# A change to a kernel

A Trainium2 kernel in raw Bass. Each change is traced through the code before it is run; then its result is given, and at the end why.

## The inputs

From the reference program:

~~~python
kernel_name = 'mk_hybrid_d1_jaxref_r8_90fca9'
~~~

The reference program's inputs, by name, type and shape:

~~~text
L0_attn_a_x: float32 [4, 1024, 128]
L0_attn_a_omega_proj_w: float32 [2016, 128]
L0_attn_a_omega_proj_b: float32 [2016]
L0_attn_a_omega_out_w: float32 [128, 64]
L0_attn_a_omega_out_b: float32 [128]
L0_attn_a_vq_proj_in_w: float32 [64, 128]
L0_attn_a_vq_proj_in_b: float32 [64]
L0_attn_a_vq_proj_out_w: float32 [128, 64]
L0_attn_a_vq_proj_out_b: float32 [128]
L0_attn_a_codebook: float32 [32, 64]
L0_attn_a_omega_mix: float32 []
L0_attn_a_vq_mix: float32 []
L0_attn_a_norm_w: float32 [128]
L0_attn_b_Wq: float32 [16, 8, 128]
L0_attn_b_bq: float32 [16, 8]
L0_attn_b_Wk: float32 [16, 8, 128]
L0_attn_b_bk: float32 [16, 8]
L0_attn_b_Wv: float32 [16, 8, 128]
L0_attn_b_bv: float32 [16, 8]
L0_attn_b_Wo: float32 [128, 128]
L0_attn_b_bo: float32 [128]
L0_ffn_router_w: float32 [8, 128]
L0_ffn_w1: float32 [8, 128, 256]
L0_ffn_w2: float32 [8, 256, 128]
~~~

## The kernel

This version passes the check below. Parts that the changes do not touch are left out, as marked.

~~~python
from contextlib import ExitStack
import concourse.bass as bass
from concourse import mybir
ALU = mybir.AluOpType
ACT = mybir.ActivationFunctionType
AX = mybir.AxisListType
F32 = mybir.dt.float32
F32R = mybir.dt.float32r
I32 = mybir.dt.int32
U32 = mybir.dt.uint32
SP, PE = mybir.EngineType.SP, mybir.EngineType.PE
P = 128
B, L, D = 4, 1024, 128
TPB = L // P
BLK = 512
NBLK = B * L // BLK
TPK = BLK // P
LNA = 4
# ... lines 19 to 23 left out
H, DH = 16, 8
HG = 4
NG = H // HG
RB = 32
STEPS = 2 * TPB
# ... lines 29 to 32 left out
C_ID, C_NMQ, C_NMK, C_IOTA, C_ONE, C_END = 0, 128, 129, 130, 162, 163
# ... lines 34 to 44 left out
RT = (2 * L + E * (P - 1)) // P
TG = 4
RGROUPS = -(-RT // TG)
PAIRS = -(-RT // 2)
GROUPS = B * NG
# ... lines 50 to 67 stand in the diff
        return "route", b - 1, kk // 10
    if g == 3 and b < B - 1 and kk in (6, 10):
# ... lines 70 to 73 left out
def max_task(s):
    G, kk = divmod(s, STEPS)
# ... lines 76 to 89 left out
def bank_order():
    AR, DR = {}, {}
# ... lines 92 to 103 left out
def hybrid_layer(nc, a, out):
    AR, DR = bank_order()
    ctx = ExitStack()
    with ctx:
        def sb(name, shape, dt=F32):
            return ctx.enter_context(nc.sbuf_tensor(name, shape, dt))
        def ps(name, shape, dt=F32):
            return ctx.enter_context(nc.psum_tensor(name, shape, dt))
        def sem(name):
            return ctx.enter_context(nc.semaphore(name))
# ... lines 114 to 118 left out
        K = sb("K", [P, NG, L], F32R)
        Q = sb("Q", [P, NG, L], F32R)
        PB = sb("PB", [P, 3, HG, BLK])
# ... lines 122 to 138 stand in the diff
        ones = sb("ones", [P, P])
        ones_r = sb("ones_r", [P, P], F32R)
        crow_r = sb("crow_r", [P, B * D], F32R)
        hb = sb("hb", [P, TPK, D])
# ... lines 143 to 149 stand in the diff
        w_om = SC[:]
        ob = SC[:, 0:1024].rearrange("p (t c) -> p t c", c=P)
# ... lines 152 to 154 left out
        qf = SC[:, 3072:4096].rearrange("p (u n) -> p u n", u=2)
# ... lines 156 to 162 left out
        pbf = PB[:].rearrange("p a j n -> p (a j n)")
        hTs = VH[:, 0:1024].rearrange("p (u n) -> p u n", u=2)
# ... lines 165 to 171 stand in the diff
        first_rows, later_rows = (hbs[:, b:b + 2].rearrange("p a i d -> p (a i d)") for b in (0, 2))
        lines_back = [v.rearrange("p (k i d) -> p k i d", k=2, d=D)
                      for v in (first_rows, SC[:, 0:2048], later_rows, first_rows)]
        hfe = hbs[:, B - 1].rearrange("p i d -> p (i d)")
# ... lines 176 to 181 stand in the diff
        ve = sb("ve", [P, LNA * TPK])
        rs = sb("rs", [P, LNA * TPK])
# ... lines 184 to 220 left out
        mxc = sb("mxc", [P, TPK, HG])
        mxr = sb("mxr", [P, TPK, HG])
# ... lines 223 to 263 left out
        misc = ps("misc", [P, BLK])
        act_banks = (six[:, 0, :], six[:, 1, :], misc[:])
        S = {n: sem(n) for n in (
            "x0_loaded", "x1_loaded", "x2_loaded", "x3_loaded", "cst_loaded", "w1_loaded", "w2_loaded",
            "wom_loaded", "vq_loaded", "attw_loaded", "wqk_loaded", "ub_loaded",
            "dve_step", "h_ready", "shift_ready", "h_scaled", "bias_loaded", "bias_turned",  "lnt_done", "ht_ready", "hlo_ready",
            "wqk_split", "pool_zeroed", "fills_done",
# ... lines 271 to 273 left out
            "cbb_ready", "a2_done", "a2_sq", "t_ready", "x1_ready",
            "empty_ready", "emptied0", "emptied1", "emptied2", "emptied3", "tri_ready", "tri_step", "rows_ready", "rows_turned", "rows_stored",
            "lgs_done", "d2_ready", "ed2_ready", "both_ready", "rank_done", "dest_ready", "tw_ready",
            "sent0", "sent1", "sent2", "sent3", "line0", "line1", "line2", "line3", "line4", "line5",
            "lines_turned", "lines_stored", "hidp_done", "rlp_done", "unitp_turned", "sqp_done", "yp_done", "yg_stored",
# ... lines 279 to 285 stand in the diff
        x_loaded = [G_(f"x{b}_loaded") for b in range(B)]
        block = ctx.enter_context(nc.Block())
        def norm_count(n):
            return NBLK // 2 + n + 1
        def ln_count(kind, n):
            return sum(LN_BLOCKS[:kind]) + n + 1
        def low_count(kind, n):
            return sum(LN_BLOCKS[1:kind]) + n + 1
# ... lines 294 to 318 left out
        def act_taken(*key):
            return G_("act_taken"), AR[key] + 1
# ... lines 321 to 335 left out
        def wait_kept(engine, f, b):
            for k in range(3):
                engine.wait_ge(G_(f"kept{k}"), 16 * RGROUPS // 3 * (sparse_index(f, b) + 1))
# ... lines 339 to 348 left out
        def _(sp):
            xv = a["x"].rearrange("b (p i) d -> p b (i d)", p=P)
            for b in range(B):
                sp.dma_start(x[:, b * L:(b + 1) * L], xv[:, b, :]).then_inc(x_loaded[b], 16)
                if b == 0:
                    sp.dma_start(cst[:], a["cst"]).then_inc(G_("cst_loaded"), 16)
            sp.dma_start(w_om, a["w_om"]).then_inc(G_("wom_loaded"), 16)
            for dst, src in ((Wout, a["woutT"]), (wpi, a["wpiT"]), (wpo, a["wpoT"]), (code, a["cb"]),
                             (row[0:1, 0, :], a["bpo"]), (row[0:1, 1, :], a["bout"]), (row[0:1, 2, :], a["bo"]),
                             (bpc[:], a["bpi"].rearrange("a n -> n a")), (bpb, a["bpi"].broadcast_to([B, VD])),
                             (mix, a["mix"].broadcast_to([P, 1])), (vqm, a["vqm"].broadcast_to([P, 1])),
                             (nwb[:], a["nw"].broadcast_to([P, D])), (bvc[:], a["bv"].rearrange("a n -> n a"))):
                sp.dma_start(dst, src).then_inc(G_("vq_loaded"), 16)
# ... lines 362 to 370 stand in the diff
                             empty.rearrange("p (o d) -> p o d", o=1).broadcast_to([P, RT, D])
                             ).then_inc(G_(f"emptied{b}"), 16)
            sp.wait_ge(G_("empty_ready"), 1)
            empty_lines(0)
            for hv in range(2):
                sp.wait_ge(G_("par_taken"), 4 * (hv + 1))
                for b in range(B):
                    sp.dma_start(Ub[hv * 32:(hv + 1) * 32, b, :],
                                 par_buf[hv][b:b + 1, :].rearrange("o (i j) -> o i j", j=OD)
                                 ).then_inc(G_("ub_loaded"), 16)
            sp.wait_ge(G_("ub_loaded"), 32 * B)
            sp.dma_start(w1s[:].rearrange("p (e h) -> p e h", e=E),
                         a["w1"].rearrange("e d h -> d e h")).then_inc(G_("w1_loaded"), 16)
# ... lines 384 to 389 stand in the diff
                if n >= 2:
                    sp.wait_ge(G_("lines_turned"), RGROUPS * (n - 1))
                for g in range(RGROUPS):
                    if n:
                        sp.wait_ge(G_(f"line{g}"), 16 * n)
                    if f and b == 0 and g == 0:
                        sp.wait_ge(G_("act_filled"), AR["exp", STEP1 - STEPS - 1, HG - 1] + 1)
                    if f and b == 0 and g == 4:
                        sp.wait_ge(G_("act_filled"), len(AR))
                    t = slice(TG * g, min(RT, TG * (g + 1)))
                    sp.dma_start(lines_in[b][:, t, :], xs[b].rearrange("(r p) d -> p r d", p=P)[:, t, :]
                                 ).then_inc(G_(f"line{g}"), 16)
            def keep_lines(f, b, g):
                n = RGROUPS * sparse_index(f, b) + g
                sp.wait_ge(G_("yg_stored"), n + 1)
                t = slice(TG * g, min(RT, TG * (g + 1)))
                sp.dma_start(yd[b].rearrange("(r p) d -> p r d", p=P)[:, t, :],
# ... lines 407 to 409 left out
            def store(b, u):
                sp.dma_start(ov[:, ds(b, 1), u, :], x[:, ds(b * L + u * BLK, BLK)]
                             .rearrange("p (o n) -> p o n", o=1)).then_inc(G_("out_stored"), 16)
            for f in range(2):
                load_lines(f, 0)
                for m in range(RGROUPS * B):
                    if m % RGROUPS == RGROUPS - 3 and m // RGROUPS + 1 < B:
# ... lines 417 to 423 stand in the diff
                    store(b, u)
            sp.wait_ge(G_("out_stored"), 16 * NBLK)
        @block.gpsimd
        def _(pl):
            pl.memset(ones[:], 1.0).then_inc(G_("fills_done"), 1)
            pl.memset(empty, 0.0).then_inc(G_("empty_ready"), 1)
            pl.wait_ge(G_("fills_done"), 1)
            pl.tensor_copy(ones_r[:], ones[:]).then_inc(G_("fills_done"), 1)
# ... lines 432 to 454 left out
            def fetch(f, b, i):
                for k in range(2):
                    pl.indirect_dma_start(lines_back[b][:, k, i, :], None, yd[b],
                                          bass.IndirectOffsetOnAxis(ap=dest[:, b, k, i:i + 1], axis=0)
                                          ).then_inc(G_(f"back{b}{i // TPK}"), 16)
# ... lines 460 to 473 left out
            def low_part(kind, n):
                pl.wait_ge(*h_copied(kind, n))
                pl.tensor_tensor(hTl[:, ds((n % 4) * BLK, BLK)], hf_block(n), hTh[:, ds((n % 4) * BLK, BLK)]
                                 .bitcast(F32), ALU.subtract).then_inc(G_("hlo_ready"), 1)
            def hf_block(n):
                return VH[:, ds(1024 + (n % 2) * BLK, BLK)]
            def early_rows(f, b):
                pl.wait_ge(G_("scale_ready"), 1)
                for c in range(TPB):
                    ins = pl.tensor_scalar(hbs[:, b, c, :], x[:, b * L + c * D:b * L + (c + 1) * D],
# ... lines 484 to 494 stand in the diff
            for n in range(6, NBLK):
                residual_add(n)
            send(0, 1)
            pl.wait_ge(G_("wqk_split"), 4)
            pl.memset(Vg[:], 0.0).then_inc(G_("pool_zeroed"), 1)
            pl.wait_ge(G_("pool_zeroed"), 1)
            pl.memset(Vg[:, :, :, :, DH:DH + 1], 1.0).then_inc(G_("pool_zeroed"), 1)
# ... lines 502 to 505 left out
            for i in range(TPK):
                fetch(0, 1, i)
            def norm_block(n):
                pl.wait_ge(G_("stats_known"), n // 2)
                pl.wait_ge(*h_turned(2, n - 1))
                for i in range(TPK):
                    c = n * TPK + i
                    ins = pl.tensor_scalar(hb[:, i, :], x[:, ds(n * BLK + i * D, D)], mv2[:, c, 0:1], rs2[:, c:c + 1],
                                           ALU.subtract, ALU.mult)
                ins.then_inc(G_("h_ready"), 1)
            def bias_block(n):
                pl.wait_ge(G_("h_ready"), norm_count(n))
                xb = x[:, ds(n * BLK, BLK)].rearrange("p (t c) -> p t c", c=D)
                pl.tensor_tensor(xb, xb, cbb[:].rearrange("p (o c) -> p o c", o=1).broadcast_to([P, TPK, D]),
                                 ALU.add).then_inc(G_("x_biased"), 1)
# ... lines 521 to 537 stand in the diff
            def mix_results(b, u, k):
                pl.wait_ge(G_(f"back{b}{u}"), 16 * TPB)
# ... lines 540 to 542 left out
                xh = x[:, ds(b * L + u * BLK, BLK)].rearrange("p (i d) -> p i d", d=D)
                mixing(pl.tensor_tensor(y, y, pw[:, b, k, half].rearrange("p (i o) -> p i o", o=1)
                                        .broadcast_to([P, TPK, D]), ALU.mult))
# ... lines 546 to 550 left out
            def minus_max(G, half):
                pl.wait_ge(G_("mx_merged"), 2 * G + half + 1)
# ... lines 553 to 561 stand in the diff
                pl.tensor_tensor(qh, turned[:], qh.bitcast(F32), ALU.add).then_inc(G_("q_shifted"), 1)
            early = Chain(pl, G_("early_step"))
# ... lines 564 to 567 left out
            def early_places(b):
                pl.wait_ge(G_("tiles_ready"), b + 1)
                early(pl.tensor_tensor(upsum[:], tilesf[:].rearrange("p (o e) -> p o e", o=1).broadcast_to([P, E, E]),
# ... lines 571 to 586 left out
                early(pl.tensor_tensor(passed[:], iota[0:1, 0:RT].rearrange("p (r o) -> p r o", o=1)
                                       .broadcast_to([1, RT, E]), ends[0:1].rearrange("p (o e) -> p o e", o=1)
                                       .broadcast_to([1, RT, E]), ALU.subtract))
# ... lines 590 to 595 left out
                pl.tensor_copy(tw[:, b, 0:RT], tef[:]).then_inc(G_("places_early"), 1)
            def mix_block(i):
# ... lines 598 to 614 stand in the diff
            for i in range(4):
# ... lines 616 to 623 stand in the diff
                    group_values(g + 1)
                minus_max(G, 1)
                if G == 0:
                    for i in range(4, 6):
                        fetch(0, 3, i)
                elif G < 4:
# ... lines 630 to 642 stand in the diff
                    minus_max(G + 1, 0)
                if g < 2 and b < B - 1:
                    low_part(2, 2 * b + 2 + g)
                    bias_block(2 * b + 2 + g)
                if g == NG - 1 and b < B - 1:
# ... lines 648 to 655 stand in the diff
                    for i in range(6, TPB):
                        fetch(0, 3, i)
                    pl.wait_ge(G_("cbb_ready"), 1)
# ... lines 659 to 664 left out
                if G == GROUPS - 1:
# ... lines 666 to 673 left out
        def _(act):
            def ht_out(kind, n, guard=None):
                act.wait_ge(*h_turned(kind, n))
# ... lines 677 to 679 left out
                bank = act_banks[AR["ln", kind, n] % ACT_BANKS] if ring else misc[:]
                act.activation(VH[:, ds(1024 + (n % 2) * BLK, BLK)], bank, ACT.Copy)
                act.activation(hTh[:, ds((n % 4) * BLK, BLK)], bank, ACT.Copy
                               ).then_inc(G_("act_taken" if ring else "ht_ready"), 1)
            def first_norm(n):
# ... lines 685 to 687 left out
                scale = rs if n >= LNA else rs2
                for i in range(TPK):
                    c = n * TPK + i
                    at = n % LNA * TPK + i
                    ins = act.activation(hbA[:, n % LNA, i, :], x[:, c * D:(c + 1) * D], ACT.Identity,
                                         bias=nms[:, c:c + 1], scale=scale[:, at:at + 1])
# ... lines 694 to 703 left out
            for c in range(8):
                act.wait_ge(G_("par_done"), c + 1)
                act.activation(par_buf[c // 4][0:B, (c % 4) * BLK:(c % 4 + 1) * BLK], big[0:B, c % 4, :], ACT.Copy
                               ).then_inc(G_("par_taken"), 1)
            def square_sums(n):
                act.wait_ge(G_("a2_done"), n + 1)
                if n:
                    act.wait_ge(G_("a2_sq"), n)
                for i in range(TPK):
# ... lines 713 to 732 stand in the diff
                act.wait_ge(G_("rows_turned"), 2 * beside_index(f, b) + u + 1)
                if f or b:
                    act.wait_ge(G_("lgs_done"), beside_index(f, b))
                act.activation(hfs[:, u * BLK:(u + 1) * BLK], rows_bank(f, b), ACT.Copy).then_inc(G_("rows_stored"), 1)
# ... lines 737 to 739 left out
            def lines_out(f, b, g):
                n = RGROUPS * sparse_index(f, b) + g
                act.wait_ge(G_("lines_turned"), n + 1)
# ... lines 743 to 745 left out
                act.activation(hTs[:, n % 2, 0:w], line_bank[:, 0:w], ACT.Copy).then_inc(G_("lines_stored"), 1)
            def result_out(f, b, g):
# ... lines 748 to 752 left out
                act.activation(ys[:, n % 3, 0:w], result_bank(n)[:, 0:w], ACT.Copy).then_inc(G_("yg_stored"), 1)
# ... lines 754 to 760 left out
            def experts(f):
                lines_out(f, 0, 0)
                for s in range(PAIRS * B):
                    b, q = divmod(s, PAIRS)
                    if q % 2 == 0 and s + 2 < PAIRS * B:
                        lines_out(f, *divmod(s // 2 + 1, RGROUPS))
                    square_pair(f, b, q)
                    if s % 2 and s >= 3:
                        result_out(f, *divmod((s - 3) // 2, RGROUPS))
# ... lines 770 to 773 left out
                            second_weight(f, route)
                    if f and s in (1, 3):
# ... lines 776 to 788 stand in the diff
                for u in range(2):
                    rows_out(0, 0, u)
                square_sums(NBLK - 1)
                second_weight(0, 0)
# ... lines 793 to 801 stand in the diff
                    rows_out(1, kk // 9 + 1, (7, 8, 10, 11).index(kk) % 2)
                elif kk == 13:
                    second_weight(1, 1)
            def attention_end(e):
                if e in (2, 3):
                    act.wait_ge(G_("obt_done"), e - 1)
                    act.activation(oT2[:, (e - 2) * BLK:(e - 1) * BLK], misc[:], ACT.Copy).then_inc(G_("obt_stored"), 1)
            def taken_bank(*key):
                act.wait_ge(G_("act_filled"), AR[key] + 1)
                return act_banks[AR[key] % ACT_BANKS]
            experts_begin()
            experts(0)
            def side_task(s):
# ... lines 815 to 817 left out
                if task[0] == "v":
                    if task[1] >= 2 and task[1] % 2 == 0:
                        act.wait_ge(G_("vg_ready"), 2 * task[1])
                    act.activation(Vst[:, (task[1] % 2) * BLK:(task[1] % 2 + 1) * BLK], taken_bank(*task), ACT.Copy
                                   ).then_inc(G_("act_taken"), 1)
                elif task[0] == "proj":
                    proj_out(*task[1:])
                elif task[0] == "route":
                    act.activation(hfe[:, task[2] * BLK:(task[2] + 1) * BLK], taken_bank(*task), ACT.Copy
                                   ).then_inc(G_("act_taken"), 1)
                elif task[0] == "turn":
                    if 2 * task[1] + task[2]:
                        act.wait_ge(G_("q_shifted"), 2 * task[1] + task[2])
                    act.activation(turned[:], taken_bank(*task), ACT.Copy).then_inc(G_("act_taken"), 1)
                elif task[0] == "rows":
                    act.activation(oT2[:, task[2] * BLK:(task[2] + 1) * BLK], taken_bank(*task), ACT.Copy
                                   ).then_inc(G_("act_taken"), 1)
                else:
                    ht_out(2, task[2], lo_free(2, task[2]))
            def acc_out(i):
# ... lines 838 to 840 left out
                act.activation(accS, acc[:], ACT.Copy).then_inc(G_("acc_stored"), 1)
            for s in range(STEP0, STEP1):
# ... lines 843 to 846 left out
                for j in range(HG if s >= 0 else 0):
# ... lines 848 to 852 left out
                    act.activation(PB[:, s % 3, j, :], scores, ACT.Exp).then_inc(G_("act_taken"), 1)
# ... lines 854 to 862 left out
        def _(dve):
# ... lines 864 to 898 left out
            def ln_norm(kind, n):
                if n:
                    dve.wait_ge(*h_turned(kind, n - 1))
# ... lines 902 to 906 left out
            for n in range(0, NBLK, LNA):
                for b in range(n // 2, (n + LNA) // 2):
                    dve.wait_ge(x_loaded[b], 16)
                mean, scale = (mv, rs) if n else (mv2, rs2)
# ... lines 911 to 938 left out
            dve.tensor_scalar(hm[:], hm[:], 1.0 / L, None, ALU.mult).then_inc(G_("hm_ready"), 1)
# ... lines 940 to 976 left out
            dve.tensor_tensor(Nn[:], misc[0:OD, 0:B * OD].rearrange("p (b j) -> p b j", b=B), Nn[:],
                              ALU.subtract).then_inc(G_("nn_ready"), 1)
# ... lines 979 to 1048 left out
            def largest_two():
# ... lines 1050 to 1052 left out
                dve.tensor_tensor(d2[:], m8b[:, :, 1], m8b[:, :, 0], ALU.subtract).then_inc(G_("d2_ready"), 1)
# ... lines 1054 to 1139 left out
            def rows(f, b):
# ... lines 1141 to 1222 left out
            def attention_end(e):
                if e == 0:
                    dve.wait_ge(G_("ot_done"), 1)
                    normalise(8 * B - 1, misc[:]).then_inc(G_("o_normed"), 1)
                elif e in (3, 4):
                    dve.wait_ge(G_("wo_done"), e - 2)
                    add_output(B - 1, e - 3, misc[:]).then_inc(G_("x_added"), 1)
# ... lines 1230 to 1232 left out
            def maxima(s, i):
                t, th = divmod((s + AHEAD) % STEPS, 2)
                dst = mxp[:, th, t, 0:HG:HG - 1] if i else mxp[:, th, t, 1:HG - 1]
                dve.reduce_max(dst, taken_slot("max", s, i).rearrange("p (a n) -> p a n", a=2),
                               AX.X).then_inc(G_("max_taken"), 1)
            def merge_maxima(s, half):
                n = 2 * ((s + AHEAD) // STEPS) + half
                dve.wait_ge(*max_taken("max", s, 1))
                if n:
                    dve.wait_ge(G_("mx_ready"), n)
                tq = slice(TPK * half, TPK * (half + 1))
                dve.tensor_tensor(mxc[:], mxp[:, 0, tq], mxp[:, 1, tq], ALU.max).then_inc(G_("mx_merged"), 1)
            def normalise(i, turned):
# ... lines 1246 to 1248 left out
                dst = ob[:, TPK * u:TPK * (u + 1), HG * DH * g:HG * DH * (g + 1)]
# ... lines 1250 to 1338 left out
        def _(pe):
# ... lines 1340 to 1395 left out
            pe.wait_ge(G_("fills_done"), 2)
# ... lines 1397 to 1419 left out
            def three(dst, wh, wl, hoff, width=BLK):
                hh, hl = hTh[:, ds(hoff, width)], hTl[:, ds(hoff, width)]
                pe.matmul(dst, wh, hh, start=True, stop=False)
                pe.matmul(dst, wl, hh, start=False, stop=False)
                return pe.matmul(dst, wh, hl, start=False, stop=True)
# ... lines 1425 to 1468 left out
            def turn_lines(f, b, g):
# ... lines 1470 to 1476 left out
                ins.then_inc(G_("lines_turned"), 1)
# ... lines 1478 to 1511 left out
            def experts(f):
# ... lines 1513 to 1515 left out
                for s in range(PAIRS * B):
# ... lines 1517 to 1533 left out
                    if f and s in (0, 1, 3, 5, 6, 8):
                        attention_end((0, 1, 3, 5, 6, 8).index(s))
                    if not f and s in (33, 36):
# ... lines 1537 to 1544 stand in the diff
                        if task % 2 == 0:
                            pe.wait_ge(G_("hlo_ready"), low_count(2, task // 2))
                        if task:
                            pe.wait_ge(G_("qkp_taken"), task)
                        project(0, task, misc[:]).then_inc(G_("qkp_done"), 1)
                units_turned(f, B - 1, PAIRS - 1)
                for q in (PAIRS - 2, PAIRS - 1):
                    lines_result(f, B - 1, q)
            def experts_begin():
# ... lines 1554 to 1560 stand in the diff
                pe.wait_ge(G_("cbr_taken"), 1)
                pe.matmul(misc[:, 0:D], ones[0:1, :], cbrow, start=True, stop=True).then_inc(G_("cbb_done"), 1)
                pe.wait_ge(G_("cbb_ready"), 1)
# ... lines 1564 to 1586 left out
            def attention_end(e):
                if e == 0:
                    pe.wait_ge(G_("acc_stored"), 8 * B)
                    turn_output(misc[:]).then_inc(G_("ot_done"), 1)
                elif e == 1:
                    pe.wait_ge(G_("o_normed"), 1)
                    output_transpose(0, misc[:]).then_inc(G_("obt_done"), 1)
                elif e == 2:
                    pe.wait_ge(G_("obt_stored"), 1)
                    output_transpose(1, misc[:]).then_inc(G_("obt_done"), 1)
                elif e == 3:
                    pe.wait_ge(G_("obt_stored"), 2)
                    output_times_wo(0, misc[:]).then_inc(G_("wo_done"), 1)
                elif e == 4:
                    pe.wait_ge(G_("x_added"), 1)
# ... lines 1602 to 1611 stand in the diff
                                    start=True, stop=True)
                return ins
# ... lines 1614 to 1621 left out
            def output_transpose(r, bank):
# ... lines 1623 to 1630 left out
            def free_bank(*key):
                n = AR[key]
                if n >= ACT_BANKS:
                    pe.wait_ge(G_("act_taken"), n - ACT_BANKS + 1)
# ... lines 1635 to 1640 left out
            def scores(s, j):
                G, kk = divmod(s, STEPS)
                u, t = divmod(kk, TPB)
                bank = free_bank("exp", s, j)
                if j == 0 and t == 0:
                    pe.wait_ge(G_("q_shifted"), 2 * G + u + 1)
                rows = slice(RB * j, RB * (j + 1))
                pe.matmul(bank, K[rows, G % NG, t * P:(t + 1) * P], Q[rows, G % NG, u * BLK:(u + 1) * BLK],
                          start=True, stop=True).then_inc(G_("act_filled"), 1)
            def first_pass(s, i):
# ... lines 1651 to 1657 stand in the diff
                    rows = slice(RB * j, RB * (j + 1))
                    ins = pe.matmul(slot[:, c * BLK:(c + 1) * BLK], Q[rows, G % NG, t * P:(t + 1) * P],
                                    K[rows, G % NG, th * BLK:(th + 1) * BLK], start=True, stop=True)
                ins.then_inc(G_("max_filled"), 1)
            def times_values(s, half):
                G, kk = divmod(s, STEPS)
                t = kk % TPB
                if half == 0:
                    pe.wait_ge(*act_taken("exp", s, HG - 1))
# ... lines 1667 to 1671 left out
                for j in range(HG):
                    ins = pe.matmul(acc[RB * j:RB * (j + 1), n], Vg[:, G % 2, t, j, :], PB[:, s % 3, j, n],
# ... lines 1674 to 1676 left out
            def fill_for_act(s):
# ... lines 1678 to 1680 left out
                if task[0] == "v":
                    values(task[1] % 2, free_bank(*task)).then_inc(G_("act_filled"), 1)
                elif task[0] == "turn":
# ... lines 1684 to 1691 stand in the diff
                    bank = free_bank(*task)
                    for i in range(TPK):
                        ins = pe.transpose(bank[:, i * P:(i + 1) * P], hbs[:, task[1], TPK * task[2] + i, :], ident)
                    ins.then_inc(G_("act_filled"), 1)
                elif task[0] == "rows":
                    pe.wait_ge(*max_taken("out", 8 * task[1] + 6 + task[2]))
                    output_transpose(task[2], free_bank(*task)).then_inc(G_("act_filled"), 1)
                else:
                    ln_transpose(task[1], task[2], free_bank(*task)).then_inc(G_("act_filled"), 1)
            def fill_for_max(s):
# ... lines 1702 to 1707 left out
                elif task[0] == "logits":
                    pe.wait_ge(*act_taken("route", task[1], 1))
# ... lines 1710 to 1713 left out
                else:
                    pe.wait_ge(*act_taken("rows", task[1], 1))
# ... lines 1716 to 1719 left out
            pe.wait_ge(G_("yg_stored"), RGROUPS * B)
            pe.wait_ge(G_("qkp_taken"), 4)
# ... lines 1722 to 1749 left out
            pe.wait_ge(G_("act_taken"), len(AR))
            experts(1)
def kernel(**inputs):
# ... lines 1753 to 1774 left out
    cst = np.zeros((P, C_END), np.float32)
    cst[:, :P] = np.eye(P)
    rows = np.arange(P) % RB
# ... lines 1778 to 1804 left out
~~~

## The check

Each version is built for the chip and then run in the instruction-level simulator with its race detector on. The run must end, and the outputs must be finite and agree with the reference within bounds. A version can fail by a data race, a semaphore race, a deadlock, NaN or inf, wrong values, a read of memory that it has not written, or a refusal by the build. The simulator fills memory that was never written with NaN and refuses most reads of bytes that still belong to an earlier tile.

## Change 1, to the kernel above

~~~diff
--- before.py
+++ after.py
@@ -50,18 +50,21 @@
 AHEAD = 13
 STEP0, STEP1 = -AHEAD, GROUPS * STEPS
 ACT_BANKS = 3
+PROJECT_AT = (0, 2, 6, 8)
+COPIES = 4
+SHIFT_ROWS = (3, 7)
 def act_task(s):
     if s < 0:
         k = s - STEP0
-        return ("v", k) if k < 2 else ("proj", 1, k - 2) if k < 6 else ("turn", 0, 0) if k == 10 else None
+        return ("v", k) if k < 2 else ("turn", 0, 0) if k == 10 else None
     G, kk = divmod(s, STEPS)
     b, g = divmod(G, NG)
     if kk == 5:
         return "turn", G, 1
     if kk == 13 and G + 1 < GROUPS:
         return "turn", G + 1, 0
-    if kk % 4 == 0 and G + 2 < GROUPS:
-        return "proj", G + 2, kk // 4
+    if g == 2 and b < B - 1 and kk in PROJECT_AT:
+        return "proj", b + 1, PROJECT_AT.index(kk)
     if g == 0 and b > 0 and kk in (6, 9):
         return "rows", b - 1, kk // 8
     if g == 2 and b == 1 and kk in (7, 10):
@@ -122,17 +125,19 @@
         SC = sb("SC", [P, 4096])
         VH = sb("VH", [P, 2048])
         Vg = sb("Vg", [P, 2, TPB, HG, RB])
-        tr = sb("tr", [P, 2, BLK], F32R)
+        parts = sb("parts", [P, 2, 2, BLK], F32R)
         turned = sb("turned", [P, BLK])
-        wqh = sb("wqh", [P, NG, P], F32R)
-        wql = sb("wql", [P, NG, P], F32R)
-        wkh = sb("wkh", [P, NG, P], F32R)
-        wkl = sb("wkl", [P, NG, P], F32R)
+        wqh = sb("wqh", [P, P], F32R)
+        wql = sb("wql", [P, P], F32R)
+        wkh = sb("wkh", [P, P], F32R)
+        wkl = sb("wkl", [P, P], F32R)
         wvT = sb("wvT", [P, H * DH])
         woT = sb("woT", [P, D])
         rwf = sb("rwf", [P, E])
         cst = sb("cst", [P, C_END])
-        bqk = sb("bqk", [P, 2 * NG])
+        bstk = sb("bstk", [1, 2, P * NG])
+        brow = sb("brow", [1, 2, P])
+        bcol = sb("bcol", [P, 2])
         nwb = sb("nwb", [P, D])
         cbb = sb("cbb", [P, D])
         small = sb("small", [P, 64])
@@ -143,7 +148,6 @@
         hbs = sb("hbs", [P, B, TPB, D])
         tri = sb("tri", [P, P], F32R)
         ident = cst[:, C_ID:C_ID + P]
-        nmq, nmk = cst[:, C_NMQ:C_NMQ + 1], cst[:, C_NMK:C_NMK + 1]
         iota = cst[:, C_IOTA:C_ONE]
         one = cst[:, C_ONE:C_END].rearrange("p (a b c) -> p a b c", a=1, b=1)
         hTa = PB[:].rearrange("p a j n -> p (a j n)")
@@ -165,7 +169,7 @@
         ys = pbf[:, 2048:3584].rearrange("p (u n) -> p u n", u=3)
         sqs = pbf[:, 3584:5120].rearrange("p (u n) -> p u n", u=3)
         rls = pbf[:, 5120:6144].rearrange("p (u n) -> p u n", u=2)
-        hfs = tr[:].rearrange("p u n -> p (u n)").bitcast(F32)
+        hfs = parts[:, 0].rearrange("p u n -> p (u n)").bitcast(F32)
         Kf = K[:].rearrange("p g n -> p (g n)").bitcast(F32)
         Qf = Q[:].rearrange("p g n -> p (g n)").bitcast(F32)
         lines_in = [(Qf if b % 2 else Kf)[:, L:L + RT * D].rearrange("p (r d) -> p r d", d=D) for b in range(B)]
@@ -176,6 +180,7 @@
         empty = turned[:, 2 * P:3 * P]
         xs = [nc.dram_tensor(f"xs{b}", (RT * P, D), F32, kind="Internal").ap() for b in range(B)]
         yd = [nc.dram_tensor(f"yd{b}", (RT * P, D), F32, kind="Internal").ap() for b in range(B)]
+        kq = [nc.dram_tensor(f"kq{q}", (P * COPIES, L), F32, kind="Internal").ap() for q in range(2)]
         wqf = Vg[:].rearrange("p a t j r -> p (a t j r)")[:, 0:2 * NG * P]
         st = sb("st", [P, LNA * TPK, 6])
         mv = sb("mv", [P, LNA * TPK, 2])
@@ -279,7 +284,8 @@
             "scale_ready", "rows_early", "both_early", "tiles_ready", "early_step", "places_early",
             "weights_ready", "stats_known", "mix_step", "pool_mixed", "kept0", "kept1", "kept2", "back00", "back01", "back10", "back11", "back20", "back21", "back30", "back31", "mixed",
             "act_filled", "act_taken", "max_filled", "max_taken", "pv_done", "acc_stored",
-            "qkp_done", "qkp_taken", "qk_split", "high_masked", "mx_ready", "pool_step", "mx_merged", "q_shifted", "qs_ready",
+            "qkp_done", "qkp_taken", "qk_split", "high_ready", "stored_k", "stored_q", "frame_ready", "brow_ready",
+            "loaded0", "loaded1", "loaded2", "loaded3", "mx_ready", "pool_step", "mx_merged", "q_shifted",
             "ot_done", "o_normed", "obt_done", "obt_stored", "wo_done", "x_added", "x_biased",
             "vg_ready", "out_stored", "mx_zeroed")}
         G_ = S.__getitem__
@@ -362,9 +368,11 @@
             for dst, src in ((wqf[:, 0:NG * P], a["wqs"]), (wqf[:, NG * P:2 * NG * P], a["wks"]),
                              (rwf[:], a["rwT"])):
                 sp.dma_start(dst, src).then_inc(G_("wqk_loaded"), 16)
-            for dst, src in ((wvT[:], a["wvT"]), (woT[:], a["woT"]), (bqk[:, 0:NG], a["bqs"]),
-                             (bqk[:, NG:2 * NG], a["bks"])):
+            for dst, src in ((wvT[:], a["wvT"]), (woT[:], a["woT"])):
                 sp.dma_start(dst, src).then_inc(G_("attw_loaded"), 16)
+            for q, bias in enumerate((a["bks"], a["bqs"])):
+                sp.dma_start(bstk[0:1, q, :], bias.rearrange("(o p) g -> o (p g)", o=1)
+                             ).then_inc(G_("attw_loaded"), 16)
             sp.dma_start(om_bias[:], a["b_om"].rearrange("o (i j) -> (o i) j", j=OD)).then_inc(G_("bias_loaded"), 16)
             def empty_lines(b):
                 sp.dma_start(xs[b].rearrange("(r p) d -> p r d", p=P),
@@ -384,6 +392,36 @@
             sp.dma_start(w2s[:], a["w2"].rearrange("e (c h) d -> h (e c) d", c=CH)).then_inc(G_("w2_loaded"), 16)
             for b in range(1, B):
                 empty_lines(b)
+            sp.wait_ge(G_("fills_done"), 1)
+            for q, fill in enumerate((ones[:], empty)):
+                sp.dma_start(kq[q].rearrange("(p k) (a n) -> p k a n", k=COPIES, n=P)[:, COPIES - 1],
+                             fill.rearrange("p (o n) -> p o n", o=1).broadcast_to([P, L // P, P])
+                             ).then_inc(G_("frame_ready"), 16)
+            def store_parts(b, task):
+                q, u = task % 2, task // 2
+                sp.wait_ge(G_("qk_split"), 4 * b + task + 1)
+                if b and task == 0:
+                    for g in range(NG):
+                        sp.wait_ge(G_(f"loaded{g}"), 32 * b)
+                rows = kq[q].rearrange("(p k) n -> p k n", k=COPIES)[:, :, u * BLK:(u + 1) * BLK]
+                high = parts[:, q, 0:1, :].bitcast(F32).broadcast_to([P, 2, BLK])
+                stored = G_("stored_q") if q else G_("stored_k")
+                sp.dma_start(rows[:, 0:2] if q else rows[:, 0:3:2], high).then_inc(stored, 16)
+                low = 2 if q else 1
+                sp.dma_start(rows[:, low:low + 1], parts[:, q, 1:2, :].bitcast(F32)).then_inc(stored, 16)
+            def load_slot(b, g):
+                if b == 0 and g == 0:
+                    sp.wait_ge(G_("frame_ready"), 32)
+                if g == 0:
+                    sp.wait_ge(G_("stored_k"), 64 * (b + 1))
+                    sp.wait_ge(G_("stored_q"), 64 * (b + 1))
+                if b:
+                    sp.wait_ge(G_("act_filled"), AR["exp", STEPS * (NG * (b - 1) + g + 1) - 1, HG - 1] + 1)
+                elif g:
+                    sp.wait_ge(G_("lines_turned"), RGROUPS * B)
+                for q, tile in enumerate((Kf, Qf)):
+                    sp.dma_start(tile[:, g * L:(g + 1) * L], kq[q][P * g:P * (g + 1), :]
+                                 ).then_inc(G_(f"loaded{g}"), 16)
             def load_lines(f, b):
                 n = sparse_index(f, b)
                 sp.wait_ge(G_(f"sent{b}"), 16 * SEND * (f + 1))
@@ -417,7 +455,20 @@
                         load_lines(f, m // RGROUPS + 1)
                     if m:
                         keep_lines(f, *divmod(m - 1, RGROUPS))
+                    if f == 0 and m in (20, 21, 22):
+                        for task in ((0,), (1, 2), (3,))[m - 20]:
+                            store_parts(0, task)
+                        if m == 22:
+                            load_slot(0, 0)
                 keep_lines(f, B - 1, RGROUPS - 1)
+                if f == 0:
+                    for g in range(1, NG):
+                        load_slot(0, g)
+                    for b in range(1, B):
+                        for task in range(4):
+                            store_parts(b, task)
+                        for g in range(NG):
+                            load_slot(b, g)
             for b in range(B):
                 for u in range(2):
                     sp.wait_ge(G_("mixed"), mixed_count(1, b, u))
@@ -484,11 +535,19 @@
                                            mv[:, c, 0:1], rs[:, c:c + 1], ALU.subtract, ALU.mult)
                     if c % TPK == TPK - 1:
                         ins.then_inc(G_("rows_early"), 1)
-            wq4 = wqf.rearrange("p (a g c) -> p a g c", a=2, g=NG)
+            wq4 = wqf.rearrange("p (a h r) -> p a h r", a=2, r=RB)
             for s, (hi, lo) in enumerate(((wqh, wql), (wkh, wkl))):
-                pl.tensor_copy(hi[:], wq4[:, s]).then_inc(G_("wqk_split"), 1)
+                whole = wq4[:, s, :, 0:DH]
+                hi, lo = (v[:].rearrange("p (h d) -> p h d", d=DH) for v in (hi, lo))
+                pl.tensor_copy(hi, whole).then_inc(G_("wqk_split"), 1)
                 pl.wait_ge(G_("wqk_split"), 2 * s + 1)
-                pl.tensor_tensor(lo[:], wq4[:, s], hi[:].bitcast(F32), ALU.subtract).then_inc(G_("wqk_split"), 1)
+                pl.tensor_tensor(lo, whole, hi.bitcast(F32), ALU.subtract).then_inc(G_("wqk_split"), 1)
+            pl.wait_ge(G_("attw_loaded"), 64)
+            for q in range(2):
+                for g in range(NG):
+                    ins = pl.tensor_copy(brow[0:1, q, 32 * g:32 * (g + 1)].rearrange("o (j d) -> o j d", d=DH),
+                                         bstk[0:1, q, :].rearrange("o (j r g) -> o g j r", r=RB, g=NG)[:, g, :, 0:DH])
+            ins.then_inc(G_("brow_ready"), 1)
             for n in range(6):
                 residual_add(n)
             send(0, 0)
@@ -521,17 +580,17 @@
             def group_values(g):
                 v = Vst.rearrange("p (t h d) -> p t h d", t=TPB, d=DH)[:, :, HG * g:HG * (g + 1), :]
                 pl.tensor_tensor(Vg[:, g % 2, :, :, 0:DH], v, one.broadcast_to([P, TPB, HG, DH]), ALU.mult).then_inc(G_("vg_ready"), 1)
-            def split_out(G, task):
-                if G == 0:
+            def split_out(b, task):
+                if b == 0:
                     pl.wait_ge(G_("qkp_taken"), task + 1)
                 else:
-                    pl.wait_ge(*act_taken("proj", G, task))
-                dst = (Q if task % 2 else K)[:, G % NG, (task // 2) * BLK:(task // 2 + 1) * BLK]
-                mask = nmq if task % 2 else nmk
-                pl.tensor_tensor(tr[:, task % 2, :], qf[:, task % 2, :], mask.broadcast_to([P, BLK]), ALU.mult
-                                 ).then_inc(G_("high_masked"), 1)
-                pl.wait_ge(G_("high_masked"), 4 * G + task + 1)
-                pl.tensor_tensor(dst, qf[:, task % 2, :], tr[:, task % 2, :].bitcast(F32), ALU.add
+                    pl.wait_ge(*act_taken("proj", b, task))
+                q, n = task % 2, 2 * b + task // 2
+                if n:
+                    pl.wait_ge(G_("stored_q") if q else G_("stored_k"), 32 * n)
+                pl.tensor_copy(parts[:, q, 0, :], qf[:, q, :]).then_inc(G_("high_ready"), 1)
+                pl.wait_ge(G_("high_ready"), 4 * b + task + 1)
+                pl.tensor_tensor(parts[:, q, 1, :], qf[:, q, :], parts[:, q, 0, :].bitcast(F32), ALU.subtract
                                  ).then_inc(G_("qk_split"), 1)
             link = Chain(pl, G_("pool_step"))
             mixing = Chain(pl, G_("mix_step"))
@@ -553,9 +612,10 @@
                 mh = MX.rearrange("p t (j r) -> p t j r", r=RB)
                 if G == 0 and half == 0:
                     pl.wait_ge(G_("mx_zeroed"), 1)
-                link(pl.tensor_scalar(mh[:, :, :, 24].bitcast(F32R), mxc[:], -1.0, None, ALU.mult))
-                link(pl.tensor_tensor(mxr[:], mxc[:], mh[:, :, :, 24], ALU.add))
-                pl.tensor_scalar(mh[:, :, :, 25], mxr[:], -1.0, None, ALU.mult).then_inc(G_("mx_ready"), 1)
+                high, low = (mh[:, :, :, r] for r in SHIFT_ROWS)
+                link(pl.tensor_scalar(high.bitcast(F32R), mxc[:], -1.0, None, ALU.mult))
+                link(pl.tensor_tensor(mxr[:], mxc[:], high, ALU.add))
+                pl.tensor_scalar(low, mxr[:], -1.0, None, ALU.mult).then_inc(G_("mx_ready"), 1)
             def shift_queries(G, half):
                 pl.wait_ge(*act_taken("turn", G, half))
                 qh = Q[:, G % NG, half * BLK:(half + 1) * BLK]
@@ -598,17 +658,14 @@
                 mix_results(2 + i // 4, i // 2 % 2, i % 2)
             low_part(2, 0)
             low_part(2, 1)
-            for i in range(TPK, TPB):
-                fetch(0, 1, i)
             for t in range(4):
                 split_out(0, t)
+                fetch(0, 1, TPK + t)
             fetch_batch(0, 2)
             pl.memset(MX, 0.0).then_inc(G_("mx_zeroed"), 1)
             pl.wait_ge(*act_taken("v", 1))
             pl.wait_ge(G_("pool_zeroed"), 2)
             group_values(0)
-            for t in range(4):
-                split_out(1, t)
             minus_max(0, 0)
             shift_queries(0, 0)
             fetch_start(0, 3)
@@ -616,8 +673,9 @@
                 fetch(0, 3, i)
             for G in range(GROUPS):
                 b, g = divmod(G, NG)
-                if G + 2 < GROUPS:
-                    split_out(G + 2, 0)
+                project = g == 2 and b < B - 1
+                if project:
+                    split_out(b + 1, 0)
                 if g < NG - 1:
                     if G:
                         pl.wait_ge(G_("pv_done"), STEPS * G)
@@ -630,13 +688,14 @@
                     mix_block(3 * G - 3)
                 if G == NG + 2:
                     early_rows(1, 0)
-                if G + 2 < GROUPS:
-                    split_out(G + 2, 1)
+                if project:
+                    split_out(b + 1, 1)
                 shift_queries(G, 1)
                 if g < 2 and b < B - 1:
                     norm_block(2 * b + 2 + g)
-                if G + 2 < GROUPS:
-                    split_out(G + 2, 2)
+                if project:
+                    split_out(b + 1, 2)
+                    split_out(b + 1, 3)
                 if 0 < G < 4:
                     mix_block(3 * G - 2)
                 if G + 1 < GROUPS:
@@ -648,8 +707,6 @@
                     pl.wait_ge(*act_taken("v", 2 * b + 3))
                     pl.wait_ge(G_("pv_done"), STEPS * G)
                     group_values(0)
-                if G + 2 < GROUPS:
-                    split_out(G + 2, 3)
                 if G + 1 < GROUPS:
                     shift_queries(G + 1, 0)
                 if G == 0:
@@ -713,20 +770,17 @@
                     ins = act.activation(sqA[:, i * D:(i + 1) * D], bank_a2(n)[:, i * P:(i + 1) * P], ACT.Square,
                                          accum_out=ssq[:, n * TPK + i:n * TPK + i + 1])
                 ins.then_inc(G_("a2_sq"), 1)
-            bqs = small[:, 8:8 + NG]
-            def proj_out(G, task):
-                n = 4 * G + task
+            def proj_out(b, task):
+                n, q = 4 * b + task, task % 2
                 if n >= 2:
                     act.wait_ge(G_("qk_split"), n - 1)
-                g, q = G % NG, task % 2
-                bias = bqs[:, g:g + 1] if q else bqk[:, NG + g:NG + g + 1]
-                if G == 0:
+                if b == 0:
                     act.wait_ge(G_("qkp_done"), task + 1)
                     bank = misc[:]
                 else:
-                    bank = taken_bank("proj", G, task)
-                act.activation(qf[:, q, :], bank, ACT.Identity, bias=bias, scale=DH ** -0.5 if q else 1.0
-                               ).then_inc(G_("act_taken" if G else "qkp_taken"), 1)
+                    bank = taken_bank("proj", b, task)
+                act.activation(qf[:, q, :], bank, ACT.Identity, bias=bcol[:, q:q + 1], scale=DH ** -0.5 if q else 1.0
+                               ).then_inc(G_("act_taken" if b else "qkp_taken"), 1)
             def lo_free(kind, n):
                 return G_("hlo_ready"), low_count(kind, n) - 2
             def rows_out(f, b, u):
@@ -776,13 +830,15 @@
                         attention_end(2 + s // 2)
                     if not f and s in (33, 36):
                         ht_out(2, (s - 33) // 3)
-                    elif not f and s in (41, 43, 45, 46):
-                        proj_out(0, (41, 43, 45, 46).index(s))
+                    elif not f and s in (38, 39, 40, 41):
+                        proj_out(0, s - 38)
                 result_out(f, B - 1, RGROUPS - 1)
             def experts_begin():
                 for n in range(NBLK - 1):
                     square_sums(n)
                 act.wait_ge(G_("cbr_done"), 1)
+                for q in range(2):
+                    act.activation(bcol[:, q:q + 1], misc[:, 384 + q:385 + q], ACT.Copy, scale=DH ** -0.5 if q else 1.0)
                 act.activation(cbrow, misc[0:1, 256:256 + D], ACT.Copy).then_inc(G_("cbr_taken"), 1)
                 act.wait_ge(G_("cbb_done"), 1)
                 act.activation(cbb[:], misc[:, 0:D], ACT.Copy).then_inc(G_("cbb_ready"), 1)
@@ -793,9 +849,7 @@
                 for u in range(2):
                     rows_out(0, 1, u)
                 second_weight(0, 1)
-                act.wait_ge(G_("attw_loaded"), 64)
-                act.activation(bqs, bqk[:, 0:NG], ACT.Copy, scale=DH ** -0.5).then_inc(G_("qs_ready"), 1)
-                act.wait_ge(G_("qs_ready"), 1)
+                act.wait_ge(G_("cbb_ready"), 1)
                 act.wait_ge(G_("ub_loaded"), 32 * B)
             def routed_late(kk):
                 if kk in (7, 8, 10, 11):
@@ -1537,8 +1591,8 @@
                         if s == 36:
                             pe.wait_ge(*h_copied(2, 0))
                         ln_transpose(2, (s - 33) // 3, misc[:]).then_inc(G_("lnt_done"), 1)
-                    elif not f and s in (41, 43, 45, 46):
-                        task = (41, 43, 45, 46).index(s)
+                    elif not f and s in (38, 39, 40, 41):
+                        task = s - 38
                         if task == 0:
                             pe.wait_ge(*h_copied(2, 1))
                             pe.wait_ge(G_("wqk_split"), 4)
@@ -1554,7 +1608,10 @@
                 for n in range(NBLK - 1):
                     second_rows(n)
                 pe.wait_ge(G_("attw_loaded"), 64)
+                pe.wait_ge(G_("brow_ready"), 1)
                 pe.wait_ge(G_("vq_loaded"), 13 * 16)
+                for q in range(2):
+                    pe.matmul(misc[:, 384 + q:385 + q], brow[0:1, q, :], ones[0:1, 0:1], start=True, stop=True)
                 pe.matmul(misc[0:1, 256:256 + D], bvc[:], woT[:], start=True, stop=False)
                 pe.matmul(misc[0:1, 256:256 + D], ones[0:1, 0:1], row[0:1, 2, :], start=False, stop=True
                           ).then_inc(G_("cbr_done"), 1)
@@ -1602,10 +1659,9 @@
                     output_times_wo(1, misc[:]).then_inc(G_("wo_done"), 1)
                 elif e == 5:
                     pe.wait_ge(G_("x_added"), 2)
-            def project(G, task, bank):
+            def project(b, task, bank):
                 wh, wl = ((wkh, wkl), (wqh, wql))[task % 2]
-                g, block = G % NG, 2 * (G // NG) + task // 2
-                return three(bank, wh[:, g, :], wl[:, g, :], (block % 4) * BLK)
+                return three(bank, wh[:], wl[:], ((2 * b + task // 2) % 4) * BLK)
             def values(r, bank):
                 for i in range(TPK):
                     ins = pe.matmul(bank[:, i * P:(i + 1) * P], hf[:, r, i * P:(i + 1) * P], wvT[:],
@@ -1651,7 +1707,7 @@
                 G, kk = divmod(s + AHEAD, STEPS)
                 t, th = divmod(kk, 2)
                 if kk == 0 and i == 0:
-                    pe.wait_ge(G_("qk_split"), 4 * G + 4)
+                    pe.wait_ge(G_(f"loaded{G % NG}"), 32 * (G // NG + 1))
                 slot = free_slot("max", s, i)
                 for c in range(2):
                     j = (HG - 1) * c if i else 1 + c
@@ -1684,8 +1740,8 @@
                     pe.wait_ge(*mx_taken(*task[1:]))
                     turn_maxima(free_bank(*task)).then_inc(G_("act_filled"), 1)
                 elif task[0] == "proj":
-                    if task[2] in (0, 2) and task[1] % NG == 0:
-                        pe.wait_ge(G_("hlo_ready"), low_count(2, 2 * (task[1] // NG) + task[2] // 2))
+                    if task[2] in (0, 2):
+                        pe.wait_ge(G_("hlo_ready"), low_count(2, 2 * task[1] + task[2] // 2))
                     project(*task[1:], free_bank(*task)).then_inc(G_("act_filled"), 1)
                 elif task[0] == "route":
                     pe.wait_ge(*rows_known(1, task[1], task[2]))
~~~

### Trace

1. Hunks in order.
 - `act_task`: "proj" only at g==2, kk in (0,2,6,8), key (b+1, task); the early "proj" at k 2..5 goes.
 - Tiles: `tr` becomes `parts` [P,2,2,512]; weights shrink to [P,P]; new `bstk`, `brow`, `bcol`. `hfs` becomes `parts[:, 0]`. `kq` is two DRAM tensors [512,1024].
 - Semaphores: `high_ready`, `stored_k/q`, `frame_ready`, `brow_ready`, `loaded0..3`.
 - SP: bias rows, frame fill, `store_parts`, `load_slot`, calls at m=20..22 and after f=0.
 - Pool: compact weight split, `brow`, new `split_out`, SHIFT_ROWS (3,7), new call places.
 - ACT: `proj_out` with `bcol`; projections at s=38..41.
 - PE: bias matmuls into `misc` 384:386, `project`, `first_pass` waits `loaded`.

2. Does the new layout give the same product? Row of `kq` is 4p+k, p=8h+d. Slot g takes rows 128g..128g+127, so p=32g..32g+31, heads 4g..4g+3, and partition 32j+4d+k. K: `rows[:, 0:3:2]` high at k=0,2, low at k=1, ones at k=3. Q: high at k=0,1, low at k=2, zero at k=3. The sum is KhQh+KlQh+KhQl plus 1·Q[k=3]. SHIFT_ROWS 3 and 7 both have k=3 (d=0,1), so both meet a K row of ones. `MX` is zero elsewhere. The arithmetic closes.

3. Weights and biases. `wq4` views 1024 columns as 2×16×32 and takes 0:8, output order h·8+d. `bstk` is p·4+g with p=32j+r; "(j r g) -> g j r" [:, g, :, 0:8] gives 32 values at 32g, the same order. `enumerate((bks, bqs))` puts K at q=0, matching `wkh` for even tasks. `bcol` q=1 carries DH^-0.5, as the activation's scale does. Whether the first eight r hold a whole channel copy is in left-out host lines.

4. Who writes `bcol` before its read? PE matmuls to `misc[:, 384+q]`, after `brow_ready` and `attw_loaded` 64. The later matmul carrying `cbr_done` completes after them, by the Trainium skill (TensorE: matmuls complete in program order). Its group's start clears has_written bits only, and the bias columns are finished, so their data stays. ACT copies after `cbr_done`, then `cbr_taken` and `cbb_ready` follow on later ACT instructions, and ACT waits `cbb_ready` 1 before any `proj_out`. Columns 384:386 do not meet 256:384; PE's next misc write waits `cbr_taken`. Closed.

5. Does the first batch hang? RT is not fully printed; the 46 and 22 step constants fit PAIRS=12, RGROUPS=6. ACT projects tasks 0..3 at s=38,39,40,41. Task 2 waits `qk_split` 1, task 3 waits `qk_split` 2; splits 0 and 1 have n=0 and no stored wait. Split 2 waits `stored_k` 32. SP stores task 0 at m=20 after `keep_lines` of group 19, needing `yg_stored` 20, which `result_out` gives at s=41, before `proj_out` in that trip. PE task 3 needs `qkp_taken` 3, from s=40. So ACT and PE never wait for split 2 there.
 At m=21 (group 20, s=43) SP stores task 1, giving `stored_q` 32, and task 2. At m=22 (s=45) task 3, then the load. `result_out` of groups 22, 23 needs groups 19, 20 kept, issued at m=20 and 21. All line loads are issued by m=15. No cycle. Pool's batch 1 fetches need group 11, kept at m=12; batch 2 fetches follow the splits.

6. Semaphore counts. Each store adds 32 to its semaphore, two per batch. `split_out(b,t)` waits 32(2b+t//2): 0,32 for b=0; 64,96 for b=1; 192,224 for b=3. The next store needs the split that follows the wait, so no later DMA can fill the count. The skill's warning on DMAs sharing a semaphore is met, since each wait wants everything issued. `load_slot` waits 64(b+1), everything too. `loaded{g}` gets 32 per batch, and the next pair is issued only after that group's scores. `frame_ready` 32 and `attw_loaded` 64 are full totals.

7. Can a load overwrite K/Q still in use? b=0, g=0: columns 0:1024, below `lines_in` starting at L. g=1..3 wait `lines_turned` 24, all line reads. For b=1, g=0 the wait is on ("exp",15,3), the last score of G=0; PE completes in order, and G=0's first pass came before. For b=3, g=3 it is G=11's last. Pool's `shift_queries` add precedes scores through `q_shifted`.
 Does Pool see the loaded Q? It waits `act_taken` turn, which follows maxima of a first pass that waited `loaded`. Closed through the chain.

8. Middle trip, G=2. PE projects at kk 0,2,6,8; its `hlo_ready` waits want blocks 2 and 3, made at G=0 and 1. Pool split(1,0), then `minus_max(2,1)` wants `mx_merged` 6, whose first pass ends at step 34, kk=2. Split(1,1) follows; ACT's kk=8 projection wants `qk_split` 6, given by it. `shift_queries(2,1)` needs the turn at kk=5. Splits 2, 3 want stored 96, from tasks 0, 1; SP is past batch 0 and waits `loaded` 32. G=4's first pass starts at step 51, after these. `minus_max(3,0)` needs step 42. No loop. Whether left-out `act_task` branches claim kk 2 or 6 at g==2 cannot be read; 5, 7, 10, 13 do not collide.

9. DRAM hazards. The frame fills row k=3 only, stores k=0..2: disjoint. `load_slot(0,0)` waits both. `store_parts(b,0)` waits every `loaded` at 32b before overwriting `kq`. The source `empty` lies in `turned`, whose first ACT write follows maxima, hence `loaded0`, hence `frame_ready`.

10. Is `hfs` safe over `parts[:, 0]`? At f=0 the first split follows s=38 on ACT and PE, long after the row tasks that must precede line loading. For f=1, the last store (G=10) is complete before `loaded0` 128, which G=12's first pass awaits; the late `rows_out` stand in left-out steps, and `tr` was in use until G=13.

11. Space and legality. `parts` +4096, weights −6144, `bstk` +4096, `brow` +1024, `bcol` +8, `bqk` −32: +3048 bytes; the total cannot be formed. SP DMAs use F32 views on both sides, so nothing casts. `parts` high and low are rounded on write by Pool, so the bytes PE reads as F32R are already rounded.

12. Forecast: no printed line leaves a hazard. The riskiest new access is the DMA into K/Q slots, closed by the "exp" wait on one side and `loaded{g}` on the other. Remaining doubt lies in space, left-out aliases and builder rules for DMA-fed F32R operands. A pass is expected.

Verdict before the run: it passes the check (chance of passing: 77 in 100).

### Result

The version passed the check. It also gave the right result on a Trainium2 chip.

## Why change 1 passed

A near version failed with a data race:

~~~text
PsumBankConflict: PSUM bank conflict (core 0): PE WRITE(misc) and the earlier Activation READ(misc) both use PSUM bank 7, partitions 0-31, and nothing orders them: the earlier instruction is Activation instruction #63 and engine PE is only synchronized with Activation instructions through #61.
Prior Instruction I-1948 : ACT Activation out=[dt.float32@bcol_set+1:[[2, 128], [1, 1]]] in=[dt.float32@misc_set+385:[[512, 128], [1, 1]], 0, 0.3535533905932738, 0] func=ActivationFunctionType.Copy 
[cut]
~~~

From that version to this one:

~~~diff
--- before.py
+++ after.py
@@ -838,7 +838,7 @@
                     square_sums(n)
                 act.wait_ge(G_("cbr_done"), 1)
-                act.activation(cbrow, misc[0:1, 256:256 + D], ACT.Copy).then_inc(G_("cbr_taken"), 1)
                 for q in range(2):
                     act.activation(bcol[:, q:q + 1], misc[:, 384 + q:385 + q], ACT.Copy, scale=DH ** -0.5 if q else 1.0)
+                act.activation(cbrow, misc[0:1, 256:256 + D], ACT.Copy).then_inc(G_("cbr_taken"), 1)
                 act.wait_ge(G_("cbb_done"), 1)
                 act.activation(cbb[:], misc[:, 0:D], ACT.Copy).then_inc(G_("cbb_ready"), 1)
~~~

The easiest place to break is `misc`, shared by the new bias columns and the `cbb` chain. PE writes `misc[:, 384 + q:385 + q]` and then `misc[0:1, 256:256 + D]`. ACT reads them all, and PE writes `misc[:, 0:D]` after `pe.wait_ge(G_("cbr_taken"), 1)`. The columns differ but the bank is one, and the Trainium skill (PSUM) says any two engines on one bank and quadrant at once collide, whatever the columns. The wait must therefore cover every ACT read.

Here the two `bcol` copies stand before the `cbrow` copy, which carries `.then_inc(G_("cbr_taken"), 1)`. ACT is strict FIFO and the increment fires on completion of its own instruction, so the wait covers all three reads.

The near version put the `cbrow` copy first. Its message names ACT #63, a read at `misc_set+385` with scale 0.3535533905932738, which is the q=1 copy. It says PE is synchronized only through #61, which matches the `cbrow` copy two instructions earlier. The PE write is likely the `misc[:, 0:D]` matmul, since the printed message does not show that instruction. `misc` has one bank, so nothing else separated them.

The trace in hindsight. The forecast was right. Step 4 decided it: it placed both `bcol` copies before the instruction that signals `cbr_taken` and noted that PE's next `misc` write waits for that. It spoke of order and columns and did not name the bank conflict that the near version met.



Steps 3, 5, 8 and 10 leaned on left-out host lines, an inferred RT, unprinted `act_task` branches and late `rows_out` places; the pass settles these for the simulator check, together with the space and F32R doubts of steps 11 and 12. The chip's right result is separate evidence: the values of that run show no sign of a collision.

To carry over. When new reads of a PSUM bank are added on one engine, check that they precede the instruction whose increment lets another engine write that bank, even at disjoint columns.
